# A change to a kernel

A Trainium2 kernel in raw Bass. Each change is traced through the code before it is run; then its result is given, and at the end why.

## The kernel

This version passes the check below. Parts that the changes do not touch are left out, as marked.

~~~python
import numpy as np
import concourse.bass as bass
from concourse import mybir
from contextlib import ExitStack
F32 = mybir.dt.float32
BF16 = mybir.dt.bfloat16
ALU = mybir.AluOpType
ACT = mybir.ActivationFunctionType
AX = mybir.AxisListType
P = 128
D = 128
SEQ = 256
TPB = SEQ // P
NH = 16
DH = D // NH
# ... lines 16 to 23 left out
BIG = 3.0e38
def chain(engine, sem, base):
    done = [0]
    def step(instruction):
        done[0] += 1
        instruction.then_inc(sem, 1)
    def settle(but=0):
        engine.wait_ge(sem, base + (done[0] - but))
    return step, settle, lambda: done[0]
def core(nc, ctx, n_batches):
    tiles = TPB * n_batches
    sb = lambda name, shape: ctx.enter_context(nc.sbuf_tensor(name, shape, F32))
    return {
        "nc": nc, "batches": n_batches, "tiles": tiles,
        "x": sb("x_stream", [P, tiles + PAD, D]),
        "moments": sb("moments", [P, tiles + PAD, 2]),
# ... lines 40 to 43 left out
        "psum": ctx.enter_context(nc.psum_tensor("banks", [P, 8, 512], F32)),
    }
def load_steps(c, ctx, x_dram, ident_dram):
# ... lines 47 to 49 left out
    sem = nc.alloc_semaphore
    x_loaded = [sem(f"x_loaded{k}") for k in range(n_chunks)]
    ident_loaded, zeroed, stats_done, moments_done = sem("ident_loaded"), sem("zeroed"), sem("l_stats"), sem("l_mom")
    stats = ctx.enter_context(nc.sbuf_tensor("l_stats_sb", [P, 8, 6], F32))
# ... lines 54 to 60 left out
        nc.vector.memset(c["moments"][:, c["tiles"]:, :], 0.0).then_inc(zeroed, 1)
# ... lines 62 to 86 left out
def rstd_steps(c, tag, double):
    nc = c["nc"]
    chain_sem, root_in, root_out = (nc.alloc_semaphore(tag + n) for n in ("r_chain", "r_in", "r_out"))
# ... lines 90 to 94 left out
    def take_rstd(dve):
        step, settle, steps = chain(dve, chain_sem, 0)
# ... lines 97 to 107 left out
        nc.vector.tensor_scalar(shifted, c["moments"][:, :, 1], LN_EPS, None, ALU.add).then_inc(root_in, 1)
# ... lines 109 to 113 left out
            step(nc.vector.tensor_tensor(shifted, shifted, c["moments"][:, :, 1], ALU.mult))
# ... lines 115 to 121 left out
def store_stage(c, out_dram):
    nc = c["nc"]
    with nc.cleanup_on_exit(), ExitStack() as ctx:
        stored = nc.alloc_semaphore("stored")
# ... lines 126 to 134 left out
def later(n, by=1):
    return not isinstance(n, int) or n >= by
def each_pair(engine, count, unit):
    for u in range(2):
        unit(u, u)
    with engine.Fori(1, count // 2) as pair:
        for u in range(2):
            unit(pair * 2 + u, u)
def normalise(engine, c, xh, n, scale, tiles=TPB):
    for t in range(tiles):
        tile = bass.ds(n * tiles + t, 1)
        ins = engine.tensor_scalar(xh[:, t, :], c["x"][:, tile, :].rearrange("p a d -> p (a d)"),
                                      c["moments"][:, tile, 0], scale[:, tile], ALU.subtract, ALU.mult)
    return ins
def normalise_by_pool(pool, nc, c, xh, n, scale, centred, tiles=TPB):
    here = bass.ds(n * tiles, tiles)
# ... lines 151 to 154 left out
MEASURE_STEPS = 2
def updater(c, ctx, tag, tiles=TPB):
    nc = c["nc"]
    sb = lambda name, shape: ctx.enter_context(nc.sbuf_tensor(tag + name, shape, F32))
    fresh, stats, fresh_moments = sb("fresh", [P, tiles, D]), sb("stats", [P, tiles, 6]), sb("fresh_moments", [P, tiles, 2])
    summed, added, measured = (nc.alloc_semaphore(tag + n) for n in ("summed", "added", "measured"))
    def add(n, delta):
        nc.vector.tensor_tensor(fresh[:, :, :], c["x"][:, bass.ds(n * tiles, tiles), :], delta, ALU.add).then_inc(summed, 1)
    def measure(dve, n, step, settle, part):
        if part == 0:
            for t in range(tiles):
                ins = nc.vector.bn_stats(stats[:, t, :], fresh[:, t, :])
            step(ins)
        elif part == 1:
            settle()
            nc.vector.tensor_scalar(c["x"][:, bass.ds(n * tiles, tiles), :], fresh[:, :, :], 0.0, None, ALU.add).then_inc(added, 1)
            for t in range(tiles):
                ins = nc.vector.bn_aggr(fresh_moments[:, t, :], stats[:, t, :])
            step(ins)
        else:
            settle()
            nc.vector.tensor_scalar(c["moments"][:, bass.ds(n * tiles, tiles), :], fresh_moments[:, :, :], 0.0, None,
                                    ALU.add).then_inc(measured, 1)
            dve.wait_ge(measured, n + 1)
    def close(dve, n, step, settle, delta):
        add(n, delta)
        dve.wait_ge(summed, n + 1)
        for part in range(3):
            measure(dve, n, step, settle, part)
    return fresh, summed, added, add, measure, close
def attention_bias_stage(c, w, x_dram, ident_dram):
    nc = c["nc"]
    scale = -1.0 / float(np.sqrt(DH))
    DEPTH = 4
    with nc.cleanup_on_exit(), ExitStack() as ctx:
        sb = lambda name, shape, dt=F32: ctx.enter_context(nc.sbuf_tensor("a_" + name, shape, dt))
        sem = lambda n: nc.alloc_semaphore("a_" + n)
# ... lines 192 to 208 left out
        fresh, summed, added, add, measure, close = updater(c, ctx, "a_")
# ... lines 210 to 213 left out
        weights, bias_in, preset, cleared, bias_neg, bq_ready = (
            sem(n) for n in ("weights", "bias_in", "preset", "cleared", "bias_neg", "bq_ready"))
        xh_done, xt_ps, xt_sb, qk_ps, v_ps, qk_sb, v_sb, parts_done, pool_chain = (
            sem(n) for n in ("xh_done", "xt_ps", "xt_sb", "qk_ps", "v_ps", "qk_sb", "v_sb", "parts_done", "pool_chain"))
        s_ready, m_done, e_done, t_done, ce_done, co_done, av_done, o_done, f_ps, f_done, dve_chain = (
# ... lines 219 to 248 left out
        def _(pool):
# ... lines 250 to 254 left out
            def split(n, u):
# ... lines 256 to 258 left out
                step, settle, steps = chain(pool, pool_chain, n * 2)
# ... lines 260 to 270 left out
        def _(act):
# ... lines 272 to 274 left out
            def copy_xt(n, u):
                act.wait_ge(xt_ps, n + 1)
                if later(n, 2):
                    act.wait_ge(v_ps, n - 1)
                nc.scalar.activation(xt[:, u], ps_xt, ACT.Copy).then_inc(xt_sb, 1)
# ... lines 280 to 333 left out
        def _(dve):
            take_moments(dve)
            take_rstd(dve)
            def norm(n):
                if later(n):
                    dve.wait_ge(xt_ps, n)
                normalise(nc.vector, c, xh, n, c["rstd"]).then_inc(xh_done, 1)
# ... lines 341 to 348 left out
            def maxima(n, s):
# ... lines 350 to 354 left out
                for qt in range(TPB):
                    ins = nc.vector.tensor_tensor_reduce(
                        out=sc[:, at, qt, :], in0=ps_s[:, s % 2, qt * SEQ:(qt + 1) * SEQ], in1=bias[:, s, qt, :],
                        scale=1.0, scalar=BIG, op0=ALU.add, op1=ALU.min, accum_out=nmax[:, at, qt:qt + 1])
# ... lines 359 to 376 left out
            def batch(n, u):
                step, settle, steps = chain(dve, dve_chain, (n - 1) * 3)
# ... lines 379 to 408 left out
            last = c["batches"] - 1
            step, settle, steps = chain(dve, dve_chain, last * 3)
# ... lines 411 to 413 left out
        def _(pe):
# ... lines 415 to 430 left out
            def project_v(n, u):
                if later(n):
                    pe.wait_ge(v_sb, n)
                    pe.wait_ge(xt_sb, n + 2)
# ... lines 435 to 471 left out
            def transpose_out(n):
                pe.wait_ge(o_done, NG * (n + 1))
                pe.wait_ge(xt_sb, n + 3)
# ... lines 475 to 498 left out
            pe.wait_ge(weights, 16 * 5)
# ... lines 500 to 507 left out
            last = c["batches"] - 1
            values(last, last % 2, NG - 1)
            transpose_out(last)
CH = 64
NC = NH * CH // P
NPIECE = 12
def causal_attention_stage(c, w):
    nc = c["nc"]
    scale = -1.0 / float(np.sqrt(CH))
    DEPTH = 4
    with nc.cleanup_on_exit(), ExitStack() as ctx:
        sb = lambda name, shape, dt=F32: ctx.enter_context(nc.sbuf_tensor("c_" + name, shape, dt))
        sem = lambda n: nc.alloc_semaphore("c_" + n)
# ... lines 521 to 531 left out
        fresh, summed, added, add, measure, close = updater(c, ctx, "c_")
# ... lines 533 to 536 left out
        weights, dve_chain = (sem(n) for n in ("weights", "dve_chain"))
        xh_done, xt_ps, xt_sb, piece_ps, act_pieces, dve_pieces = (
            sem(n) for n in ("xh_done", "xt_ps", "xt_sb", "piece_ps", "act_pieces", "dve_pieces"))
        passed, passed_pool, s_ready, m_done, e_done, inverted, n_done, t_done, ce_done, co_done, av_done, o_done, y_ps = (
            sem(n) for n in ("passed", "passed_pool", "s_ready", "m_done", "e_done", "inverted", "n_done", "t_done", "ce_done",
                             "co_done", "av_done", "o_done", "y_ps"))
        n_weights = 16 * 5
        HALF = NPIECE // 2
# ... lines 545 to 548 left out
        def _(sp):
            for dst, src in ((wq, "wq"), (wk, "wk"), (wv, "wv"), (mask, "mask")):
                sp.dma_start(dst[:, :], w[src]).then_inc(weights, 16)
            sp.dma_start(wo[:, :, :], w["wo"]).then_inc(weights, 16)
        @block.gpsimd
        def _(pool):
            def divide(n, s):
                at = s % DEPTH
                pool.wait_ge(inverted, n * NH + s + 1)
                pool.sem_inc(passed_pool, 1)
# ... lines 559 to 566 left out
        def copy_piece(copy, n, u, i):
# ... lines 568 to 573 left out
            t, half = divmod(i - 8, 2)
            return copy(v[:, u, t, half * 512:(half + 1) * 512], bank)
        @block.scalar
        def _(act):
            take_roots(act)
            def copy_xt(n):
                act.wait_ge(xt_ps, n + 1)
                if later(n):
                    act.wait_ge(piece_ps, NPIECE * n)
                nc.scalar.activation(xt[:, :], ps_xt, ACT.Copy).then_inc(xt_sb, 1)
            def piece(n, u, i):
# ... lines 585 to 589 left out
                copy_piece(lambda out, in_: nc.scalar.activation(out, in_, ACT.Copy), n, u, i).then_inc(act_pieces, 1)
            def exps(n, s):
# ... lines 592 to 595 left out
                for t, span in SPAN:
                    ins = nc.scalar.activation(prob[:, at, span], sc[:, at, span], ACT.Exp, bias=nmax[:, at, t:t + 1],
                                               scale=-1.0, accum_out=total[:, at, t:t + 1])
                ins.then_inc(e_done, 1)
            def copy_pt(n, s):
# ... lines 601 to 603 left out
                nc.scalar.activation(pt[:, s % 4, :], ps_t[:, s % 2, 0:P + SEQ], ACT.Copy).then_inc(co_done, 1)
            def copy_out(n, pr):
# ... lines 606 to 608 left out
                nc.scalar.activation(ot[:, pr, :], ps_o[:, pr % 2, 0:SEQ], ACT.Copy).then_inc(o_done, 1)
# ... lines 610 to 631 left out
        def _(dve):
            take_rstd(dve)
            def norm(n):
                if later(n):
                    dve.wait_ge(xt_ps, n)
                normalise(nc.vector, c, xh, n, c["rstd"]).then_inc(xh_done, 1)
# ... lines 638 to 644 left out
            def maxima(n, s):
# ... lines 646 to 649 left out
                dve.sem_inc(passed, 1)
                for t, span in SPAN:
                    in1 = mask[:, P:SEQ] if t == 0 else mask[:, :]
                    ins = nc.vector.tensor_tensor_reduce(
                        out=sc[:, at, span], in0=ps_s[:, s % 2, span], in1=in1, scale=1.0, scalar=BIG, op0=ALU.add,
# ... lines 655 to 670 left out
            norm(0)
            for i in range(1, NPIECE, 2):
                piece(0, 0, i)
            norm(1)
            dve.wait_ge(weights, n_weights)
# ... lines 676 to 679 left out
            def batch(n, u):
                step, settle, steps = chain(dve, dve_chain, (n - 1) * 2)
                for pr in range(NC):
# ... lines 683 to 692 left out
                    if pr in (2, 3, 4) and later(n):
                        dve.wait_ge(summed, n)
                        measure(dve, n - 1, step, settle, pr - 2)
                    if pr == 6:
                        norm(n + 2)
                    invert(*following[1])
            each_pair(dve, c["batches"], batch)
            last = c["batches"] - 1
            step, settle, steps = chain(dve, dve_chain, last * 2)
            add_result(last)
            dve.wait_ge(summed, last + 1)
            for part in range(3):
                measure(dve, last, step, settle, part)
        @block.tensor
        def _(pe):
            def transpose_x(n):
                pe.wait_ge(xh_done, n + 1)
                if later(n):
                    pe.wait_ge(dve_pieces, HALF * n)
                for t in range(TPB):
                    ins = nc.tensor.transpose(ps_xt[:, t * P:(t + 1) * P], xh[:, t, :], c["ident"][:, :])
                ins.then_inc(xt_ps, 1)
            def piece(n, i):
                if i == 0:
                    pe.wait_ge(xt_sb, n + 1)
                elif i >= 2:
                    pe.wait_ge(dve_pieces if i % 2 else act_pieces, HALF * n + i // 2)
# ... lines 720 to 725 left out
                else:
                    t, half = divmod(i - 8, 2)
                    ins = nc.tensor.matmul(bank, xt[:, t * P:(t + 1) * P], wv[:, half * 512:(half + 1) * 512], start=True, stop=True)
                ins.then_inc(piece_ps, 1)
            def scores(n, u, pr):
                if pr == 0:
                    pe.wait_ge(act_pieces, HALF * n + 4)
                    pe.wait_ge(dve_pieces, HALF * n + 4)
                if pr or later(n):
                    pe.wait_ge(m_done, n * NH + 2 * pr)
                for t, span in reversed(SPAN):
                    for j in range(2):
                        rows = slice(j * CH, (j + 1) * CH)
# ... lines 739 to 748 left out
            def values(n, u, ch):
                pe.wait_ge(ce_done, n * NC + ch + 1)
                pe.wait_ge(co_done, n * NC + ch + 1)
                if ch == 0:
                    pe.wait_ge(act_pieces, HALF * (n + 1))
                    pe.wait_ge(dve_pieces, HALF * (n + 1))
                if ch >= 2 or later(n):
                    pe.wait_ge(o_done, n * NC + ch - 1)
                if ch == 1 and later(n):
                    pe.wait_ge(summed, n)
                for t in range(TPB):
                    for j in range(2):
                        head = 2 * ch + j
                        queries = slice(0, SEQ) if t == 0 else slice(P, SEQ)
                        weights_t = pt[:, head % 4, 0:SEQ] if t == 0 else pt[:, head % 4, SEQ:SEQ + P]
                        ins = nc.tensor.matmul(ps_o[j * CH:(j + 1) * CH, ch % 2, queries], v[:, u, t, head * CH:(head + 1) * CH],
                                               weights_t, start=t == 0, stop=t == TPB - 1, tile_position=(0, j * CH))
                ins.then_inc(av_done, 1)
            def project_out(n):
                pe.wait_ge(o_done, NC * (n + 1))
                for t in range(TPB):
                    for ch in range(NC):
                        ins = nc.tensor.matmul(ps_y[:, t * P:(t + 1) * P], ot[:, ch, t * P:(t + 1) * P], wo[:, ch, :],
                                               start=ch == 0, stop=ch == NC - 1)
                ins.then_inc(y_ps, 1)
            pe.wait_ge(weights, n_weights)
            transpose_x(0)
            for i in range(NPIECE):
                piece(0, i)
            scores(0, 0, 0)
            scores(0, 0, 1)
            def batch(n, u):
                for pr in range(NC):
                    for j in range(2):
                        transpose_p(n, 2 * pr + j)
                    if pr == 0:
                        transpose_x(n + 1)
                    for i in AT_PAIR[pr]:
                        piece(n + 1, i)
                    if pr == 0 and later(n):
                        project_out(n - 1)
                    scores(n, u, pr + 2) if pr + 2 < NC else scores(n + 1, 1 - u, pr + 2 - NC)
                    values(n, u, pr)
            each_pair(pe, c["batches"], batch)
            last = c["batches"] - 1
            project_out(last)
def gated_expert_stage(c, w, tag, out_dram=None):
    nc = c["nc"]
# ... lines 797 to 802 stand in the diff
        w_in = sb("w_in", [P, 2, 2, H])
        w_so, w2, wg = sb("w_so", [P, D]), sb("w2", [P, NE, D]), sb("wg", [P, NE])
        gbias, order = sb("gbias", [P, BT, NE]), sb("order", [P, BT, NE])
        xh, xt = sb("xh", [P, BT, D]), sb("xt", [P, 2, BTOK])
        gate = sb("gate", [P, 2, BTOK])
        hid = sb("hid", [P, 2, 2, BTOK])
# ... lines 809 to 822 stand in the diff
        block = ctx.enter_context(nc.Block())
        @block.sync
        def _(sp):
            for dst, src in ((w_in, "in"), (w_so, "shared_out"), (w2, "w2"), (wg, "gate"), (gbias, "gbias"), (order, "order")):
                sp.dma_start(dst[tuple(slice(None) for _ in dst.shape)], w[src]).then_inc(weights, 16)
            if out_dram is not None:
                dst = out_dram.rearrange("b (t p) d -> p (b t) d", p=P)
                def store(n, u):
                    here = bass.ds(n * BT, BT)
                    sp.wait_ge(added, n + 1)
                    sp.dma_start(dst[:, here, :], c["x"][:, here, :]).then_inc(stored, 16)
                each_pair(sp, blocks, store)
                sp.wait_ge(stored, 16 * blocks)
        @block.tensor
        def _(pe):
            def transpose_x(n):
                pe.wait_ge(xh_done, n + 1)
                if later(n):
                    pe.wait_ge(logit_sb, n)
                for t in range(BT):
                    ins = nc.tensor.transpose(ps_xt[:, t * P:(t + 1) * P], xh[:, t, :], c["ident"][:, :])
                ins.then_inc(xt_ps, 1)
            def logits(n, u):
                pe.wait_ge(xt_sb, n + 1)
                for t in range(BT):
                    ins = nc.tensor.matmul(ps_logit[:, t, :], xt[:, u, t * P:(t + 1) * P], wg[:, :], start=True, stop=True)
                ins.then_inc(logit_ps, 1)
            def hidden(n, u, k):
                if k or later(n):
                    pe.wait_ge(hid_done, n * 2 + k)
                for ab in range(2):
                    ins = nc.tensor.matmul(ps_ab[:, ab], w_in[:, k, ab, :], xt[:, u], start=True, stop=True)
                ins.then_inc(ab_ps, 1)
# ... lines 856 to 875 stand in the diff
            transpose_x(0)
            logits(0, 0)
            hidden(0, 0, 0)
            transpose_x(1)
# ... lines 880 to 892 stand in the diff
        def _(pool):
            def norm(n):
# ... lines 895 to 904 stand in the diff
            def copy_xt(n, u):
                act.wait_ge(xt_ps, n + 1)
# ... lines 907 to 912 stand in the diff
                    act.wait_ge(hid_done, n * 2 + k - 1)
                nc.scalar.activation(gate[:, k, :], ps_ab[:, 0], ACT.Silu).then_inc(gate_sb, 1)
# ... lines 915 to 928 stand in the diff
            dve.sem_inc(rstd_done, 1)
            wide = lambda t: t.rearrange("p (a o) -> p a o", o=1).broadcast_to([P, BT, NE])
            def multiply(n, u, k):
                dve.wait_ge(gate_sb, n * 2 + k + 1)
                if later(n, 2):
                    dve.wait_ge(r_ps if k else so_ps, n * 4 - 4 if k else n - 1)
                nc.vector.tensor_tensor(hid[:, u, k, :], gate[:, k, :], ps_ab[:, 1], ALU.mult).then_inc(hid_done, 1)
            def gate_front(n, g_step, g_settle):
                dve.wait_ge(logit_ps, n + 1)
                nc.vector.tensor_tensor(logit[:, :, :], ps_logit, gbias[:, :, :], ALU.add).then_inc(logit_sb, 1)
                dve.wait_ge(logit_sb, n + 1)
                g_step(nc.vector.tensor_reduce(peak[:, :], logit[:, :, :], AX.X, ALU.max))
                g_settle()
                nc.vector.tensor_tensor(logit[:, :, :], logit[:, :, :], wide(peak[:, :]), ALU.subtract).then_inc(exp_in, 1)
            def gate_back(n, u, i, g_step, g_settle):
                if i == 0:
                    dve.wait_ge(exp_out, n + 1)
                    g_step(nc.vector.tensor_reduce(total[:, :], prob[:, :, :], AX.X, ALU.add))
                    return
                g_settle()
                if i == 1:
                    g_step(nc.vector.reciprocal(total[:, :], total[:, :]))
                elif i == 2:
                    g_step(nc.vector.tensor_tensor(prob[:, :, :], prob[:, :, :], wide(total[:, :]), ALU.mult))
                elif i < 8:
                    g_step(pick_step(nc, i - 3, pick1[:, :, :], prob[:, :, :], order[:, :, :], peak[:, :], cand[:, :, :]))
                elif i == 8:
                    g_step(nc.vector.scalar_tensor_tensor(left[:, :, :], pick1[:, :, :], -2.0, prob[:, :, :], ALU.mult, ALU.add))
                elif i < 14:
                    g_step(pick_step(nc, i - 9, pick2[:, :, :], left[:, :, :], order[:, :, :], peak[:, :], cand[:, :, :]))
# ... lines 959 to 988 stand in the diff
            multiply(0, 0, 0)
# ... lines 990 to 1009 stand in the diff
NE = 8
EH = 32
NHALF = NE * EH // P
def pick_step(nc, i, picked, values, order, peak, cand):
    wide = lambda t: t.rearrange("p (a o) -> p a o", o=1).broadcast_to([P, BT, NE])
    if i == 0:
        return nc.vector.tensor_reduce(peak, values, AX.X, ALU.max)
    if i == 1:
        return nc.vector.tensor_tensor(cand, values, wide(peak), ALU.is_equal)
    if i == 2:
        return nc.vector.tensor_tensor(cand, cand, order, ALU.mult)
    if i == 3:
        return nc.vector.tensor_reduce(peak, cand, AX.X, ALU.max)
    return nc.vector.tensor_tensor(picked, cand, wide(peak), ALU.is_equal)
def expert_stage(c, w, tag):
    nc = c["nc"]
    blocks = c["tiles"] // BT
    with nc.cleanup_on_exit(), ExitStack() as ctx:
        sb = lambda name, shape, dt=F32: ctx.enter_context(nc.sbuf_tensor(tag + name, shape, dt))
        sem = lambda n: nc.alloc_semaphore(tag + n)
        w1, w1s, b1 = sb("w1", [P, NE, EH]), sb("w1s", [P, NE, EH]), sb("b1", [P, NHALF])
        lns, lnb, wg = (sb(n, [P, NE]) for n in ("lns", "lnb", "wg"))
        own = sb("own", [P, NHALF, NE])
        foldsum = sb("foldsum", [P, NHALF])
        folded = sb("folded", [P, NHALF, NE])
        w2, b2 = sb("w2", [P, NHALF, D]), sb("b2", [NE, D])
        spread32, spread = sb("spread32", [NE, NHALF, P]), sb("spread", [NE, NHALF, P], BF16)
        order = sb("order", [P, BT, NE])
        xh, xt = sb("xh", [P, BT, D]), sb("xt", [P, 2, BTOK])
        hid, masked = (sb(n, [P, 2, NHALF, BTOK]) for n in ("hid", "masked"))
        peak, cand, picked = sb("peak", [P, BT]), sb("cand", [P, BT, NE]), sb("picked", [P, BT, NE])
        pick32, pick16 = sb("pick32", [NE, 2, BTOK]), sb("pick16", [NE, 2, BTOK], BF16)
        fresh, summed, added, add, measure, close = updater(c, ctx, tag, BT)
        ps_xt, ps_h, ps_small, ps_pick, ps_mask, ps_y = (
            c["psum"][:, 0], c["psum"][:, 1:3], c["psum"][:, 3], c["psum"][:, 4], c["psum"][:, 5:7], c["psum"][:, 7])
        ps_logit = ps_small[:, 0:BT * NE].rearrange("p (t e) -> p t e", e=NE)
        ps_fold = ps_small[:, 64:64 + NHALF * NE].rearrange("p (t e) -> p t e", e=NE)
        weights, rstd_done, centred, fold_ps, ready, w_chain, dve_chain = (
            sem(n) for n in ("weights", "rstd_done", "centred", "fold_ps", "ready", "w_chain", "dve_chain"))
        xh_done, xt_ps, xt_sb, h_ps, logit_ps, h_sb, picked_done, pick_ps, pick_sb, mask_ps, masked_done, y_ps = (
            sem(n) for n in ("xh_done", "xt_ps", "xt_sb", "h_ps", "logit_ps", "h_sb", "picked_done", "pick_ps", "pick_sb",
# ... lines 1051 to 1053 left out
        block = ctx.enter_context(nc.Block())
        @block.sync
        def _(sp):
            for dst, src in ((w1, "w1"), (b1, "b1"), (lns, "lns"), (lnb, "lnb"), (wg, "wg"), (own, "own"), (w2, "w2"),
                             (b2, "b2"), (spread32, "spread"), (order, "order")):
                sp.dma_start(dst[tuple(slice(None) for _ in dst.shape)], w[src]).then_inc(weights, 16)
        @block.tensor
        def _(pe):
            pe.wait_ge(weights, n_weights)
# ... lines 1063 to 1067 left out
            def transpose_x(n):
                pe.wait_ge(xh_done, n + 1)
                if later(n):
                    pe.wait_ge(xt_sb, n)
                for t in range(BT):
                    ins = nc.tensor.transpose(ps_xt[:, t * P:(t + 1) * P], xh[:, t, :], c["ident"][:, :])
                ins.then_inc(xt_ps, 1)
            def products(n, u):
                pe.wait_ge(xt_sb, n + 1)
# ... lines 1077 to 1079 left out
                for t in range(BT):
                    ins = nc.tensor.matmul(ps_logit[:, t, :], xt[:, u, t * P:(t + 1) * P], wg[:, :], start=True, stop=True)
                ins.then_inc(logit_ps, 1)
# ... lines 1083 to 1086 left out
            def pick(n):
# ... lines 1088 to 1090 left out
                for t in range(BT):
# ... lines 1092 to 1100 left out
            def back(n, u):
                pe.wait_ge(masked_done, n + 1)
                if later(n):
                    pe.wait_ge(summed, n)
                for t in range(BT):
# ... lines 1106 to 1110 left out
            def unit(n, u):
                products(n + 1, 1 - u)
                spread_picks(n, u)
                if later(n):
                    back(n - 1, 1 - u)
                transpose_x(n + 2)
                pick(n + 1)
# ... lines 1118 to 1121 left out
            each_pair(pe, blocks, unit)
            back(blocks - 1, (blocks - 1) % 2)
        @block.gpsimd
        def _(pool):
            def norm(n):
                if later(n):
                    pool.wait_ge(xt_ps, n)
                normalise_by_pool(pool, nc, c, xh, n, c["rstd2"], centred, BT).then_inc(xh_done, 1)
            pool.wait_ge(rstd_done, 1)
            norm(0)
            norm(1)
            each_pair(pool, blocks, lambda n, u: norm(n + 2))
        @block.scalar
        def _(act):
            take_roots(act)
            def copy_xt(n, u):
                act.wait_ge(xt_ps, n + 1)
                if later(n, 2):
                    act.wait_ge(h_ps, n - 1)
                nc.scalar.activation(xt[:, u], ps_xt, ACT.Copy).then_inc(xt_sb, 1)
            def ahead(n, u):
                act.wait_ge(h_ps, n + 1)
                if later(n, 2):
                    act.wait_ge(masked_done, n - 1)
                for k in range(NHALF):
                    ins = nc.scalar.activation(hid[:, u, k, :], ps_h[:, k], ACT.Gelu, bias=b1[:, k:k + 1])
                ins.then_inc(h_sb, 1)
                copy_xt(n + 1, 1 - u)
                act.wait_ge(pick_ps, n + 1)
                if later(n, 2):
                    act.wait_ge(y_ps, n - 1)
                nc.scalar.activation(pick16[:, u, :], ps_pick[0:NE, :], ACT.Copy)
                nc.scalar.activation(pick32[:, u, :], ps_pick[0:NE, :], ACT.Copy).then_inc(pick_sb, 1)
            act.wait_ge(ready, 1)
            copy_xt(0, 0)
            ahead(0, 0)
            each_pair(act, blocks, lambda n, u: ahead(n + 1, 1 - u))
        @block.vector
        def _(dve):
            take_rstd(dve)
            dve.sem_inc(rstd_done, 1)
            w_step, w_settle, _ = chain(dve, w_chain, 0)
            dve.wait_ge(weights, n_weights)
# ... lines 1165 to 1173 left out
            def choose(n, step, settle):
                dve.wait_ge(logit_ps, n + 1)
# ... lines 1176 to 1194 left out
            def unit(n, u):
                step, settle, steps = chain(dve, dve_chain, n * 6)
                choose(n + 1, step, settle)
                mask(n, u)
                if later(n):
                    finish(n - 1, step, settle)
                else:
                    dve.sem_inc(dve_chain, MEASURE_STEPS)
                assert steps() == (6 if later(n) else 4)
            choose(0, w_step, w_settle)
            each_pair(dve, blocks, unit)
            step, settle, steps = chain(dve, dve_chain, blocks * 6)
# ... lines 1207 to 1209 left out
def linear_attention_stage(c, w):
# ... lines 1211 to 1213 left out
    with nc.cleanup_on_exit(), ExitStack() as ctx:
        sb = lambda name, shape, dt=F32: ctx.enter_context(nc.sbuf_tensor("b_" + name, shape, dt))
        sem = lambda n: nc.alloc_semaphore("b_" + n)
# ... lines 1217 to 1230 left out
        fresh, summed, added, add, measure, close = updater(c, ctx, "b_")
# ... lines 1232 to 1236 left out
        weights, preset, rstd_done, centred, dve_chain, measure_chain, passed, ordered, order_ps, placed = (
            sem(n) for n in ("weights", "preset", "rstd_done", "centred", "dve_chain", "measure_chain", "passed", "ordered",
                             "order_ps", "placed"))
        xh_done, xt_ps, xt_sb, qk_ps, v_ps, raw_done, qk_sb, v_sb, kn_sum, kn_done, kv_ps, kv_sb = (
            sem(n) for n in ("xh_done", "xt_ps", "xt_sb", "qk_ps", "v_ps", "raw_done", "qk_sb", "v_sb", "kn_sum", "kn_done",
                             "kv_ps", "kv_sb"))
        s_ready, m_done, av_done, o_done, f_ps, f_done, at_ps, at_sb, y_ps, y_used = (
            sem(n) for n in ("s_ready", "m_done", "av_done", "o_done", "f_ps", "f_done", "at_ps", "at_sb", "y_ps", "y_used"))
# ... lines 1245 to 1248 left out
        def _(sp):
            for dst, src in ((wq, "wq"), (wk, "wk"), (wv, "wv"), (wo, "wo"), (bv, "bv"), (bk_row, "bk_row"), (bo, "bo"),
                             (bqk, "bqk"), (own, "own"), (causal, "causal")):
                sp.dma_start(dst[:, :], w[src]).then_inc(weights, 16)
        @block.gpsimd
        def _(pool):
            def norm(n):
                if later(n):
                    pool.wait_ge(xt_ps, n)
                normalise_by_pool(pool, nc, c, xh, n, c["rstd"], centred).then_inc(xh_done, 1)
# ... lines 1259 to 1262 left out
            pool.wait_ge(rstd_done, 1)
            norm(0)
            norm(1)
            def features(n, u):
# ... lines 1267 to 1269 left out
                pool.sem_inc(passed, 1)
# ... lines 1271 to 1283 left out
        def _(act):
            take_roots(act)
            def copy_xt(n, u):
                act.wait_ge(xt_ps, n + 1)
                if later(n, 2):
                    act.wait_ge(v_ps, n - 1)
                nc.scalar.activation(xt[:, u], ps_xt, ACT.Copy).then_inc(xt_sb, 1)
# ... lines 1291 to 1296 left out
            def copy_out(n, half):
                act.wait_ge(av_done, n * NG + 2 * half + 2)
                if half == 0 and later(n):
                    act.wait_ge(f_ps, n)
                nc.scalar.activation(ot[:, 2 * half:2 * half + 2, :].rearrange("p g q -> p (g q)"), ps_o,
                                     ACT.Copy).then_inc(o_done, 1)
            def copy_att(n):
# ... lines 1304 to 1306 left out
                nc.scalar.activation(att_t[:, :], ps_at, ACT.Copy).then_inc(at_sb, 1)
# ... lines 1308 to 1322 left out
        def _(dve):
            take_rstd(dve)
            dve.sem_inc(rstd_done, 1)
# ... lines 1326 to 1338 left out
            def state(n, u):
# ... lines 1340 to 1342 left out
                nc.vector.tensor_tensor(kv[:, u, :, 0:KV], ps_kv.rearrange("p (h v) -> p h v", v=KV), own_by[:, :, :],
                                        ALU.mult).then_inc(kv_sb, 1)
            def mask(n, k):
# ... lines 1346 to 1349 left out
                nc.vector.tensor_tensor(am[:, k].rearrange("p b i t q -> p (b i t) q"),
                                        ps_s[:, two].rearrange("p b (j q) -> p (b j) q", q=P), every_block, ALU.mult).then_inc(m_done, 1)
            def divide(n, step, settle):
# ... lines 1353 to 1358 left out
                nc.vector.tensor_tensor(att[:, :, :].rearrange("p t (h d) -> p (t h) d", d=DH), outs[:, :, 0:DH],
                                        rec[:, :].rearrange("p (a o) -> p a o", o=1).broadcast_to([P, TPB * NH, DH]),
                                        ALU.mult).then_inc(f_done, 1)
            def divide_chain(n):
                return chain(dve, dve_chain, n * 2)[0:2]
            def measure_all(n):
                step, settle, steps = chain(dve, measure_chain, n * MEASURE_STEPS)
                dve.wait_ge(summed, n + 1)
# ... lines 1367 to 1369 left out
            def add_result(n):
                dve.wait_ge(y_ps, n + 1)
                nc.vector.tensor_tensor(delta[:, :, :], ps_y.rearrange("p (t d) -> p t d", t=TPB),
                                        bo[:, :].rearrange("p (o d) -> p o d", o=1).broadcast_to([P, TPB, D]), ALU.add).then_inc(y_used, 1)
# ... lines 1374 to 1407 left out
            last = c["batches"] - 1
# ... lines 1409 to 1412 left out
        def _(pe):
# ... lines 1414 to 1439 left out
            def scores(n, u, half):
# ... lines 1441 to 1444 left out
                for i in range(2):
                    for t in range(TPB):
                        here, at = slice(t * P, (t + 1) * P), (i * TPB + t) * P
# ... lines 1448 to 1519 left out
            last = c["batches"] - 1
# ... lines 1521 to 1525 left out
NUNIT = P // UQ
REL_W = SEQ + P - 1
def attention_relative_stage(c, w):
    nc = c["nc"]
    scale = -1.0 / float(np.sqrt(DH))
    with nc.cleanup_on_exit(), ExitStack() as ctx:
        sb = lambda name, shape, dt=F32: ctx.enter_context(nc.sbuf_tensor("r_" + name, shape, dt))
        sem = lambda n: nc.alloc_semaphore("r_" + n)
# ... lines 1534 to 1548 left out
        fresh, summed, added, add, measure, close = updater(c, ctx, "r_")
# ... lines 1550 to 1552 left out
        weights, preset, bq_ready, table_chain, table_done, pool_chain, dve_chain = (
            sem(n) for n in ("weights", "preset", "bq_ready", "table_chain", "table_done", "pool_chain", "dve_chain"))
        xh_done, xt_ps, xt_sb, qk_ps, v_ps, qk_sb, v_sb, parts_done, stacked, spread_done = (
            sem(n) for n in ("xh_done", "xt_ps", "xt_sb", "qk_ps", "v_ps", "qk_sb", "v_sb", "parts_done", "stacked", "spread_done"))
# ... lines 1557 to 1561 left out
        STEPS = NUNIT // 2
# ... lines 1563 to 1589 left out
        def _(pool):
# ... lines 1591 to 1596 left out
            def split(n, u):
# ... lines 1598 to 1602 left out
                step, settle, steps = chain(pool, pool_chain, n * 1)
# ... lines 1604 to 1617 left out
        def _(act):
            take_roots(act)
            def copy_xt(n, u):
                act.wait_ge(xt_ps, n + 1)
                if later(n, 2):
                    act.wait_ge(v_ps, n - 1)
                nc.scalar.activation(xt[:, u], ps_xt, ACT.Copy).then_inc(xt_sb, 1)
# ... lines 1625 to 1702 left out
        def _(dve):
            take_rstd(dve)
            bvb = bv[:, :].rearrange("p (o h d) -> p o h d", o=1, h=NH).broadcast_to([P, TPB, NH, DH])
            def norm(n):
                if later(n):
                    dve.wait_ge(xt_ps, n)
                normalise(nc.vector, c, xh, n, c["rstd"]).then_inc(xh_done, 1)
# ... lines 1710 to 1741 left out
            def batch(n, u):
                step, settle, steps = chain(dve, dve_chain, (n - 1) * 3)
# ... lines 1744 to 1760 left out
            step, settle, steps = chain(dve, table_chain, 0)
# ... lines 1762 to 1779 left out
            last = c["batches"] - 1
            step, settle, steps = chain(dve, dve_chain, last * 3)
# ... lines 1782 to 1787 left out
        def _(pe):
# ... lines 1789 to 1906 left out
            last = c["batches"] - 1
# ... lines 1908 to 1912 left out
def lay_out(inputs):
# ... lines 1914 to 1963 left out
    hidden = a["L1_ffn_w_shared_out"].shape[0]
# ... lines 1965 to 2005 left out
~~~

## The check

Each version is built for the chip and then run in the instruction-level simulator with its race detector on. The run must end, and the outputs must be finite and agree with the reference within bounds. A version can fail by a data race, a semaphore race, a deadlock, NaN or inf, wrong values, a read of memory that it has not written, or a refusal by the build. The simulator fills memory that was never written with NaN and refuses most reads of bytes that still belong to an earlier tile.

## Change 1, to the kernel above

~~~diff
--- before.py
+++ after.py
@@ -797,6 +797,7 @@
     blocks = c["tiles"] // BT
     H = w["shared_out"].shape[0]
     HALF = NE // 2
+    PAIR = 2
     with nc.cleanup_on_exit(), ExitStack() as ctx:
         sb = lambda name, shape, dt=F32: ctx.enter_context(nc.sbuf_tensor(tag + name, shape, dt))
         sem = lambda n: nc.alloc_semaphore(tag + n)
@@ -809,14 +810,21 @@
         logit, prob, left, cand, pick1, pick2 = (sb(n, [P, BT, NE]) for n in ("logit", "prob", "left", "cand", "pick1", "pick2"))
         weight = sb("weight", [P, 2, BT, NE])
         peak, total = sb("peak", [P, BT]), sb("total", [P, BT])
-        fresh, summed, added, add, measure, close = updater(c, ctx, tag, BT)
+        acc = sb("acc", [P, BT, D])
+        scaled = sb("scaled", [P, 2, PAIR, HALF, D])
+        sums = sb("sums", [P, PAIR, HALF // 2, D])
+        so = sb("so", [P, 2, BT, D])
+        partial = sb("partial", [P, BT, D])
+        stats, fresh_moments = sb("stats", [P, BT, 6]), sb("fresh_moments", [P, BT, 2])
         ps_xt, ps_ab, ps_r, ps_so = c["psum"][:, 0], c["psum"][:, 1:3], c["psum"][:, 3:7], c["psum"][:, 7]
         ps_logit = ps_xt[:, 0:BT * NE].rearrange("p (t e) -> p t e", e=NE)
-        weights, stored, rstd_done, centred, dve_chain, gate_chain = (
-            sem(n) for n in ("weights", "stored", "rstd_done", "centred", "dve_chain", "gate_chain"))
-        xh_done, xt_ps, xt_sb, logit_ps, logit_sb, exp_in, exp_out, ab_ps, gate_sb, hid_done, so_ps, r_ps, r_used, weighed = (
+        weights, stored, rstd_done, centred, dve_chain, gate_chain, pool_chain = (
+            sem(n) for n in ("weights", "stored", "rstd_done", "centred", "dve_chain", "gate_chain", "pool_chain"))
+        xh_done, xt_ps, xt_sb, logit_ps, logit_sb, exp_in, exp_out, ab_ps, gate_sb, hid_done = (
             sem(n) for n in ("xh_done", "xt_ps", "xt_sb", "logit_ps", "logit_sb", "exp_in", "exp_out", "ab_ps", "gate_sb",
-                             "hid_done", "so_ps", "r_ps", "r_used", "weighed"))
+                             "hid_done"))
+        so_ps, so_sb, r_ps, by_act, by_dve, partial_done, weighed, added, measured = (
+            sem(n) for n in ("so_ps", "so_sb", "r_ps", "by_act", "by_dve", "partial_done", "weighed", "added", "measured"))
         n_weights = 16 * 6
         GATE = 16
         take_roots, take_rstd = rstd_steps(c, tag, double=False)
@@ -856,20 +864,18 @@
             def shared(n, u):
                 pe.wait_ge(hid_done, n * 2 + 1)
                 if later(n):
-                    pe.wait_ge(summed, n)
+                    pe.wait_ge(so_sb, n)
                 for t in range(BT):
                     ins = nc.tensor.matmul(ps_so[:, t * P:(t + 1) * P], hid[:, u, 0, t * P:(t + 1) * P], w_so[:, :], start=True, stop=True)
                 ins.then_inc(so_ps, 1)
             def routed(n, u, k):
                 if k == 0:
                     pe.wait_ge(hid_done, n * 2 + 2)
-                if k >= 2:
-                    pe.wait_ge(r_used, n * 4 + k - 1)
-                elif later(n):
-                    pe.wait_ge(r_used, n * 4 + k - 1)
-                for t in range(2):
-                    tile, half = (k // 2) * 2 + t, k % 2
-                    ins = nc.tensor.matmul(ps_r[:, (k % 2) * 2 + t], hid[:, u, 1, tile * P:(tile + 1) * P],
+                if k >= 2 or later(n):
+                    pe.wait_ge(by_dve if k % 2 else by_act, n * 2 + k // 2)
+                for t in range(PAIR):
+                    tile, half = (k // 2) * PAIR + t, k % 2
+                    ins = nc.tensor.matmul(ps_r[:, half * PAIR + t], hid[:, u, 1, tile * P:(tile + 1) * P],
                                            w2[:, half * HALF:(half + 1) * HALF, :].rearrange("p e d -> p (e d)"), start=True, stop=True)
                 ins.then_inc(r_ps, 1)
             pe.wait_ge(weights, n_weights)
@@ -880,13 +886,13 @@
             hidden(0, 0, 1)
             def unit(n, u):
                 shared(n, u)
+                logits(n + 1, 1 - u)
                 routed(n, u, 0)
-                logits(n + 1, 1 - u)
+                hidden(n + 1, 1 - u, 0)
                 routed(n, u, 1)
-                hidden(n + 1, 1 - u, 0)
                 routed(n, u, 2)
+                hidden(n + 1, 1 - u, 1)
                 transpose_x(n + 2)
-                hidden(n + 1, 1 - u, 1)
                 routed(n, u, 3)
             each_pair(pe, blocks, unit)
         @block.gpsimd
@@ -895,10 +901,31 @@
                 if later(n):
                     pool.wait_ge(xt_ps, n)
                 normalise_by_pool(pool, nc, c, xh, n, c["rstd"], centred, BT).then_inc(xh_done, 1)
+            def gather(n, u, half, step, settle):
+                pool.wait_ge(by_act, n * 2 + half + 1)
+                if half:
+                    settle()
+                step(nc.gpsimd.tensor_tensor(sums[:, :, :, :], scaled[:, half, :, 0:HALF // 2, :], scaled[:, half, :, HALF // 2:, :], ALU.add))
+                settle()
+                step(nc.gpsimd.tensor_tensor(sums[:, :, 0, :], sums[:, :, 0, :], sums[:, :, 1, :], ALU.add))
+                settle()
+                pool.wait_ge(so_sb, n + 1)
+                if later(n):
+                    pool.wait_ge(added, n)
+                here = slice(half * PAIR, (half + 1) * PAIR)
+                step(nc.gpsimd.tensor_tensor(partial[:, here, :], sums[:, :, 0, :], so[:, u, here, :], ALU.add))
+                settle()
+                pool.sem_inc(partial_done, 1)
+            def unit(n, u):
+                step, settle, steps = chain(pool, pool_chain, n * 6)
+                norm(n + 2)
+                gather(n, u, 0, step, settle)
+                gather(n, u, 1, step, settle)
+                assert steps() == 6
             pool.wait_ge(rstd_done, 1)
             norm(0)
             norm(1)
-            each_pair(pool, blocks, lambda n, u: norm(n + 2))
+            each_pair(pool, blocks, unit)
         @block.scalar
         def _(act):
             take_roots(act)
@@ -907,6 +934,11 @@
                 if later(n, 2):
                     act.wait_ge(ab_ps, (n - 1) * 2)
                 nc.scalar.activation(xt[:, u], ps_xt, ACT.Copy).then_inc(xt_sb, 1)
+            def copy_so(n, u):
+                act.wait_ge(so_ps, n + 1)
+                if later(n, 2):
+                    act.wait_ge(partial_done, (n - 1) * 2)
+                nc.scalar.activation(so[:, u].rearrange("p t d -> p (t d)"), ps_so, ACT.Copy).then_inc(so_sb, 1)
             def silu(n, k):
                 act.wait_ge(ab_ps, n * 2 + k + 1)
                 if later(n):
@@ -915,14 +947,32 @@
             def exp(n):
                 act.wait_ge(exp_in, n + 1)
                 nc.scalar.activation(prob[:, :, :], logit[:, :, :], ACT.Exp).then_inc(exp_out, 1)
-            def ahead(n, u):
-                exp(n)
-                silu(n, 0)
-                copy_xt(n + 1, 1 - u)
-                silu(n, 1)
+            def scale(n, u, half):
+                if half == 0:
+                    act.wait_ge(weighed, n + 1)
+                act.wait_ge(r_ps, n * 4 + 2 * half + 1)
+                if later(n):
+                    act.wait_ge(partial_done, n * 2 + half - 1)
+                for t in range(PAIR):
+                    for e in range(HALF):
+                        tile = half * PAIR + t
+                        ins = nc.scalar.activation(scaled[:, half, t, e, :], ps_r[:, t, e * D:(e + 1) * D], ACT.Copy,
+                                                   scale=weight[:, u, tile, e:e + 1])
+                ins.then_inc(by_act, 1)
             copy_xt(0, 0)
-            ahead(0, 0)
-            each_pair(act, blocks, lambda n, u: ahead(n + 1, 1 - u))
+            exp(0)
+            silu(0, 0)
+            copy_xt(1, 1)
+            silu(0, 1)
+            def unit(n, u):
+                copy_so(n, u)
+                scale(n, u, 0)
+                exp(n + 1)
+                silu(n + 1, 0)
+                scale(n, u, 1)
+                silu(n + 1, 1)
+                copy_xt(n + 2, u)
+            each_pair(act, blocks, unit)
         @block.vector
         def _(dve):
             take_rstd(dve)
@@ -959,30 +1009,46 @@
                 elif i == 14:
                     g_step(nc.vector.tensor_tensor(pick1[:, :, :], pick1[:, :, :], pick2[:, :, :], ALU.add))
                 else:
+                    if later(n, 2):
+                        dve.wait_ge(by_act, n * 2 - 2)
                     nc.vector.tensor_tensor(weight[:, u, :, :], prob[:, :, :], pick1[:, :, :], ALU.mult).then_inc(weighed, 1)
-            def add_shared(n):
-                dve.wait_ge(so_ps, n + 1)
-                add(n, ps_so.rearrange("p (t d) -> p t d", t=BT))
-                dve.wait_ge(summed, n + 1)
-                dve.wait_ge(weighed, n + 1)
-            def add_routed(n, u, k, step, settle, between=None):
-                dve.wait_ge(r_ps, n * 4 + k + 1)
+            def accumulate(n, u, half, step, settle, between):
+                dve.wait_ge(r_ps, n * 4 + 2 * half + 2)
+                if half == 0:
+                    dve.wait_ge(weighed, n + 1)
                 for e in range(HALF):
-                    for t in range(2):
-                        tile, expert = (k // 2) * 2 + t, (k % 2) * HALF + e
-                        acc = fresh[:, tile, :]
-                        ins = nc.vector.scalar_tensor_tensor(acc, ps_r[:, (k % 2) * 2 + t, e * D:(e + 1) * D],
-                                                             weight[:, u, tile, expert:expert + 1], acc, ALU.mult, ALU.add)
-                        last = e == HALF - 1 and t == 1
+                    for t in range(PAIR):
+                        tile = half * PAIR + t
+                        base = acc[:, tile, :] if e else c["x"][:, bass.ds(n * BT + tile, 1), :].rearrange("p a d -> p (a d)")
+                        ins = nc.vector.scalar_tensor_tensor(acc[:, tile, :], ps_r[:, PAIR + t, e * D:(e + 1) * D],
+                                                             weight[:, u, tile, HALF + e:HALF + e + 1], base, ALU.mult, ALU.add)
+                        last = e == HALF - 1 and t == PAIR - 1
                         if last:
-                            ins.then_inc(r_used, 1)
+                            ins.then_inc(by_dve, 1)
                         else:
                             step(ins)
-                        if between:
-                            between(e * 2 + t)
+                        between(e * PAIR + t)
                         if not last:
                             settle(but=1)
-                dve.wait_ge(r_used, n * 4 + k + 1)
+                dve.wait_ge(by_dve, n * 2 + half + 1)
+            def close(n, step, settle):
+                here = c["x"][:, bass.ds(n * BT, BT), :]
+                dve.wait_ge(partial_done, n * 2 + 2)
+                nc.vector.tensor_tensor(here, acc[:, :, :], partial[:, :, :], ALU.add).then_inc(added, 1)
+                dve.wait_ge(added, n + 1)
+                if out_dram is not None:
+                    return
+                for t in range(BT):
+                    ins = nc.vector.bn_stats(stats[:, t, :], c["x"][:, bass.ds(n * BT + t, 1), :].rearrange("p a d -> p (a d)"))
+                step(ins)
+                settle()
+                for t in range(BT):
+                    ins = nc.vector.bn_aggr(fresh_moments[:, t, :], stats[:, t, :])
+                step(ins)
+                settle()
+                nc.vector.tensor_scalar(c["moments"][:, bass.ds(n * BT, BT), :], fresh_moments[:, :, :], 0.0, None,
+                                        ALU.add).then_inc(measured, 1)
+                dve.wait_ge(measured, n + 1)
             dve.wait_ge(weights, n_weights)
             g_step, g_settle, g_steps = chain(dve, gate_chain, 0)
             gate_front(0, g_step, g_settle)
@@ -990,20 +1056,19 @@
             multiply(0, 0, 1)
             for i in range(GATE):
                 gate_back(0, 0, i, g_step, g_settle)
+            gate_front(1, g_step, g_settle)
+            assert g_steps() == GATE + 1
+            STEPS = 2 * (PAIR * HALF - 1) + (MEASURE_STEPS if out_dram is None else 0)
             def unit(n, u):
-                step, settle, steps = chain(dve, dve_chain, n * (4 * 7 + MEASURE_STEPS))
-                g_step, g_settle, g_steps = chain(dve, gate_chain, (n + 1) * GATE)
-                add_shared(n)
-                add_routed(n, u, 0, step, settle)
-                gate_front(n + 1, g_step, g_settle)
-                add_routed(n, u, 1, step, settle)
+                step, settle, steps = chain(dve, dve_chain, n * STEPS)
+                g_step, g_settle, g_steps = chain(dve, gate_chain, (n + 1) * GATE + 1)
                 multiply(n + 1, 1 - u, 0)
-                add_routed(n, u, 2, step, settle, lambda i: gate_back(n + 1, 1 - u, i, g_step, g_settle))
+                accumulate(n, u, 0, step, settle, lambda i: gate_back(n + 1, 1 - u, i, g_step, g_settle))
                 multiply(n + 1, 1 - u, 1)
-                add_routed(n, u, 3, step, settle, lambda i: gate_back(n + 1, 1 - u, 8 + i, g_step, g_settle))
-                for part in range(3):
-                    measure(dve, n, step, settle, part)
-                assert steps() == 4 * 7 + MEASURE_STEPS and g_steps() == GATE
+                accumulate(n, u, 1, step, settle, lambda i: gate_back(n + 1, 1 - u, 8 + i, g_step, g_settle))
+                gate_front(n + 2, g_step, g_settle)
+                close(n, step, settle)
+                assert steps() == STEPS and g_steps() == GATE
             each_pair(dve, blocks, unit)
 BT = 4
 BTOK = BT * P
~~~

### Trace

1. The diff, hunk by hunk.
- Head: `PAIR = 2` is added.
- Buffers and names: `updater` goes. `acc`, `scaled`, `sums`, `so`, `partial`, `stats` and `fresh_moments` come, with `pool_chain`, `so_sb`, `by_act`, `by_dve`, `partial_done`, `added` and `measured`. `r_used` and `summed` go.
- PE: `shared` waits on `so_sb`. `routed` waits on `by_act`/`by_dve`. The order inside `unit` changes.
- Pool: `gather` and `unit` are added.
- ACT: `copy_so` and `scale` are added, the prologue is written out without `ahead`, and `unit` is new.
- DVE: `weight` gains a wait on `by_act`. `accumulate` and `close` replace `add_shared`, `add_routed` and `measure`. `gate_front(1)` moves into the prologue, and `unit` calls `gate_front(n + 2, ...)`.

2. Buffers. Added per partition, in bytes: acc 2048, scaled 2·2·4·128·4 = 8192, sums 2048, so 4096, partial 2048, with `fresh` (2048) gone. That is about 16 KiB net. The full total cannot be formed because H and `tiles` are not printed. All the new tiles lie in SBUF, so `gather` on Pool touches no PSUM.

3. PSUM bank ownership. `ps_r[:, half * PAIR + t]` puts even k in banks 3-4 and odd k in banks 5-6. ACT reads `ps_r[:, t, ...]` and DVE reads `ps_r[:, PAIR + t, ...]`. Could a reader see the wrong k? `r_ps` reaches 4n+k+1. Scale half 0/1 waits for 4n+1/4n+3, which is k=0/2. Accumulate waits for 4n+2/4n+4, which is k=1/3. Reuse: k=0 of block n waits `by_act` 2n, k=2 waits 2n+1, and `by_dve` does the same for k=1 and k=3. Each value is the count of the previous reader of that pair of banks. A product is 4·128 = 512 fp32, one bank.

4. `scaled` reuse. `partial_done` rises to 2n+1 and 2n+2 in block n. Scale(n, half) waits `n * 2 + half - 1`: 2n-1 for half 0, the end of gather(n-1, 0), and 2n for half 1. Both protect the right slot, and n=0 needs none.

5. `so` and `partial`. Shared(n) waits `so_sb` n, so bank 7 has been copied. `copy_so(n)` waits `partial_done` (n-1)*2, the end of both gathers of n-2, the last users of that slot. Gather writes `partial` after `added` n, when close(n-1) has read it. Close waits `partial_done` 2n+2. The `pool.sem_inc(partial_done, 1)` follows a `settle()` on the Pool chain, so the increment is not a mere dispatch signal.

6. `gather` arithmetic and Pool hazards. Operands are [P,2,2,128] in and out, then [P,2,128]. Each dependent Pool instruction is preceded by `settle()`. Three steps per half make 6, agreeing with `assert steps() == 6` and base n*6.

7. `accumulate` order. Element index is e*2+t, so index i+1 updates the tile of index i-1. After step i, `settle(but=1)` requires i-1 complete. e=0 reads `c["x"]`, later tiles read `acc`. Seven steps per half: 14 plus 2 measure steps equals STEPS. Close needs indices 6 and 7. `dve.wait_ge(by_dve, ...)` awaits 7, and the Trainium skill's PSUM page makes the VectorE queue strict FIFO, index 6 being ahead of it.

8. `weight`. gate_back(m, 15) for m≥2 waits `by_act` 2m-2, the count after both scales of m-2, which used the same slot. DVE's own reads of m-2 are older on its queue and were awaited through `by_dve`. The consumers wait `weighed` n+1.

9. ACT's new operand. `scale=weight[:, u, tile, e:e + 1]` is a [P,1] SBUF pointer. The Trainium skill's ScalarE page admits scale as such a per-partition pointer and PSUM as input.

10. Gate-chain counts. The prologue takes 1 (front 0) + 15 (back 0) + 1 (front 1) = 17, matching GATE + 1. Each unit has 15 from gate_back plus 1 from front = 16, and base (n+1)*16+1 continues from 17. The asserts hold.

11. First-trip schedule. Prologue front(1) needs `logit_ps` 2. PE unit 0 does shared(0), which needs `hid_done` 1 from `multiply(0, 0, 0)`, then logits(1), which needs `xt_sb` 2 from ACT's prologue `copy_xt(1, 1)`. That one needs transpose_x(1), gated by `logit_sb` 1 from front(0). The chain opens, and front(1) completes. Bank 0 is rewritten by transpose_x(2) only after `logit_sb` 2.

12. Middle trip. DVE unit n ends with front(n+2), needing `logit_ps` n+3. That count comes from logits(n+2), called in PE unit n+1 through `logits(n + 1, 1 - u)`. PE gets there: routed 3 of n needs `by_dve` 2n+1 (accumulate half 0 done), and shared(n+1) needs `hid_done` 2n+3 and `so_sb` n+1, both already issued. logits(n+2) needs `xt_sb` n+3 from `copy_xt(n + 2, u)` at ACT's unit end. So the middle trips proceed, with DVE leaning on PE's next unit.

13. Last trip: is there a next PE unit? Take blocks = B. PE calls logits(0,0) in the prologue and logits(n+1) for n = 0..B-1, which is B+1 calls. The only increment is `ins.then_inc(logit_ps, 1)` in `logits`, so the final value is B+1. The diff's context shows `each_pair(pe, blocks, unit)` followed at once by `@block.gpsimd`, with no trailing logits call.
DVE's last unit has n = B-1 and runs `gate_front(n + 2, ...)` with argument B+1, whose first line is `dve.wait_ge(logit_ps, n + 1)`, i.e. ≥ B+2. With B = 2, the wait is for 4 and the value stops at 3. The call is unconditional. Before the change the fronts went only to B, needing B+1, which balanced.

14. Consequence. DVE stops before `close(B-1)`, so `added` stays at B-1. In the stage with `out_dram`, the sync engine's `sp.wait_ge(added, n + 1)` never meets B. Without it, DVE still never ends the block.

15. Other tails. ACT's last `copy_xt` is for block B+1 and needs `xt_ps` B+2: transposes 0, 1 and 2..B+1 give B+2. exp(B) needs `exp_in` B+1, which front(B) in unit B-2 supplies. Pool's gathers need only `by_act` and `so_sb`, both balanced. Only the `logit_ps` count is short.

16. Weighing. The data orderings traced above close, and the shortage in step 13 is independent of timing: one wait asks for one more increment than exists. The forecast is a hang in the last DVE unit of this stage, whether the build or the simulator reports it.

Verdict before the run: it deadlocks (chance of passing: 3 in 100).

### Result

The version deadlocked.

~~~text
DeadlockException: Deadlock detected!
simulate(): machine quiescent with 7 timeline(s) still parked — deadlock:
  The program has branches, so an instruction said to be still to come may never run.
  Core 0: DVE is stuck at I-9967 (TensorTensor, kernel.py:988): g0_logit_ps (Sem110) is 17 and must be >= 18. Everything found on this core that adds to it has run; PE I-8889 (Matmult, kernel.py:856) is the last in program order.
  Core 0: ACT is stuck at I-10003 (EventSemaphore): barrier_Pool_Activation_PE_DVE_SP_release (Sem97) is 0 and must be >= 1. PL I-10012 (EventSemaphore, just before kernel.py:801) would add 4, but comes 1 instruction after I-10011, where PL is stuck; 5 more instructions would add to it.
  Core 0: SP is stuck at I-10009 (EventSemaphore, just after kernel.py:835): barrier_Pool_Activation_PE_DVE_SP_release (Sem97) is 0 and must be >= 1. PL I-10012 (EventSemaphore, just before kernel.py:801) would add 4, but comes 1 instruction after I-10011, where PL is stuck; 5 more instructions would add to it.
  Core 0: PL is stuck at I-10011 (EventSemaphore, just before kernel.py:801): barrier_Pool_Activation_PE_DVE_SP_gather (Sem96) is 3 and must be >= 4. DVE I-10006 (Drain) would add 1, but comes 18 instructions after I-9967, where DVE is stuck; 20 more instructions would add to it.
  Core 0: PE is stuck at I-10005 (EventSemaphore): barrier_Pool_Activation_PE_DVE_SP_release (Sem97) is 0 and must be >= 1. PL I-10012 (EventSemaphore, just before kernel.py:801) would add 4, but comes 1 instruction after I-1001
~~~

## Trying a fix

Step 13 found this fault: the message's DVE wait on g0_logit_ps, 17 against 18, is its B+1 against B+2 with B = 16, at `gate_front(17)`. PE must supply one trailing `logits(blocks + 1, ...)`, which keeps the hoisted fronts and every chain count.

~~~diff
--- before.py
+++ after.py
@@ -896,4 +896,5 @@
                 routed(n, u, 3)
             each_pair(pe, blocks, unit)
+            logits(blocks + 1, (blocks + 1) % 2)
         @block.gpsimd
         def _(pool):
~~~

The call raises `logit_ps` to B+2. It waits for `xt_sb` B+2, which the last `copy_xt(n + 2, u)` supplies, and it reads that same slot of `xt`. Bank 0 is free once that copy ends. No tile or chain count changes. The remaining risk is a race or wrong value in the final `close` or in the later stage with `out_dram`, which the hang hid. The buffer orderings recounted from the code hold, so a pass is likely. Chance of passing: 87 in 100.

The patched version passed the check.

The run confirms that one trailing `logits` call ends the hang and that the version then agrees with the reference; the patched version was not run on a chip. The patch cures the fault, since PE now makes the increment that the last front waits for. It keeps the hoisted fronts and gives up no overlap of the change, but computes one more block of logits from padding. DVE is another place to mend: the front for `n + 1` called again before the `multiply` and `gate_back` calls of the unit, without the prologue's front for block 1 and with the chain base set back. That takes back the hoist of the fronts.

## Why change 1 failed

A wait must not ask for more increments than its producer makes. The rule comes from the code and the message. Before the change the DVE `unit` called `gate_front(n + 1, ...)`, so the last front was for block B and the producer's B+1 increments were enough.

A chip would hang too (not run): the code leaves the wait unsatisfiable, which the Trainium skill's page on debugging hangs lists as a cause.

The trace in hindsight. The forecast was right, and step 13 decided it. Step 15 is false where it says "Pool's gathers need only `by_act` and `so_sb`": `gather` also has `pool.wait_ge(added, n)`, as step 5 itself says, and settles on its own chain. Its last value, B-1, comes from `close(B-2)`, so the finding stands. Two wordings slip without touching the forecast: in step 7 it is the later experts, not "later tiles", that read `acc`, since both tiles read `c["x"]` at e=0; and in step 12 the DVE unit does not end with the front, since `close(n, step, settle)` follows it. The first run ended in a hang and left the orderings closed in steps 3 to 8 unsettled; the patched version keeps those lines and passed with the race detector on. Step 2 left the space total open because of unprinted sizes; the build accepted it.

To carry over. When a consumer call in a software pipeline is moved further ahead, recount on the last trip the highest semaphore value it waits for against all the increments its producer makes, with those before and after the loop included.
